# A change to a kernel

A Trainium2 kernel in raw Bass. Each change is traced through the code before it is run; then its result is given, and at the end why.

## The inputs

From the reference program:

~~~python
kernel_name = 'mk_prb_d1_jaxref_r4_b90430'
_drawn_inputs = setup_inputs
def setup_inputs(seed: int=0):
    np.random.seed(seed)
    _w = jnp.asarray
    def _L0_attn_setup():
        import jax, jax.numpy as jnp
        import numpy as np
        B, S, D, H = (4, 512, 256, 16)
        DH = D // H
        key = jax.random.key(seed)
        ks = jax.random.split(key, 9)
        sc = 0.02
        return {'x': jax.random.normal(ks[0], (B, S, D), jnp.float32), 'WQ': jax.random.normal(ks[1], (D, D), jnp.float32) * sc, 'bQ': jax.random.normal(ks[2], (D,), jnp.float32) * sc, 'WK': jax.random.normal(ks[3], (D, D), jnp.float32) * sc, 'bK': jax.random.normal(ks[4], (D,), jnp.float32) * sc, 'WV': jax.random.normal(ks[5], (D, D), jnp.float32) * sc, 'bV': jax.random.normal(ks[6], (D,), jnp.float32) * sc, 'WO': jax.random.normal(ks[7], (DH, D), jnp.float32) * sc, 'bO': jax.random.normal(ks[8], (D,), jnp.float32) * sc}
    _L0_attn_in = _L0_attn_setup()
    def _L0_ffn_setup():
        import jax, jax.numpy as jnp
        import numpy as np
        LORA_DIM = 16
        LORA_TOKEN_INDEX = 1
        B, S, D, H = (4, 512, 256, 1024)
        key = jax.random.key(seed)
        ks = jax.random.split(key, 6)
        x = jax.random.normal(ks[0], (B, S, D), dtype=jnp.float32)
        W1 = jax.random.normal(ks[1], (H, D), dtype=jnp.float32) * 0.02
        b1 = jnp.zeros((H,), dtype=jnp.float32)
        W2 = jax.random.normal(ks[2], (D, H), dtype=jnp.float32) * 0.02
        b2 = jnp.zeros((D,), dtype=jnp.float32)
        scale = jnp.asarray(0.001, dtype=jnp.float32)
        return {'x': x, 'W1': W1, 'b1': b1, 'W2': W2, 'b2': b2, 'scale': scale}
    _L0_ffn_in = _L0_ffn_setup()
    _d = {'L0_attn_x': _L0_attn_in['x'], 'L0_attn_WQ': _L0_attn_in['WQ'], 'L0_attn_bQ': _L0_attn_in['bQ'], 'L0_attn_WK': _L0_attn_in['WK'], 'L0_attn_bK': _L0_attn_in['bK'], 'L0_attn_WV': _L0_attn_in['WV'], 'L0_attn_bV': _L0_attn_in['bV'], 'L0_attn_WO': _L0_attn_in['WO'], 'L0_attn_bO': _L0_attn_in['bO'], 'L0_ffn_W1': _L0_ffn_in['W1'], 'L0_ffn_b1': _L0_ffn_in['b1'], 'L0_ffn_W2': _L0_ffn_in['W2'], 'L0_ffn_b2': _L0_ffn_in['b2'], 'L0_ffn_scale': _L0_ffn_in['scale']}
    _x0 = _d['L0_attn_x']
    _d['L0_attn_x'] = jax.random.normal(jax.random.fold_in(jax.random.key(seed), 1), (4, 2048, 256), dtype=_x0.dtype)
    del _x0
    return _d
def setup_inputs(seed=0):
    import zlib
    import numpy as np
    out = dict(_drawn_inputs(seed))
    spreads = {'L0_ffn_b1': (0.0, 0.8), 'L0_ffn_b2': (0.0, 0.318)}
    factors = {'L0_attn_WQ': 8.0,
     'L0_attn_bQ': 8.0,
     'L0_attn_WK': 8.0,
     'L0_attn_bK': 64.0,
     'L0_attn_WV': 8.0,
     'L0_attn_bV': 8.0,
     'L0_attn_WO': 6.253}
    for name, (base, spread) in spreads.items():
        noise = np.random.default_rng([zlib.crc32(name.encode()), seed]).standard_normal(out[name].shape)
        drawn = base * np.exp(spread * noise) if base else spread * noise
        out[name] = jnp.asarray(drawn.astype(out[name].dtype))
    for name, factor in factors.items():
        out[name] = (out[name] * factor).astype(out[name].dtype)
    return out
~~~

## The kernel

This version passes the check below. Parts that the changes do not touch are left out, as marked.

~~~python
from contextlib import ExitStack
import concourse.bass as bass
from concourse import mybir
from concourse.alu_op_type import AluOpType as ALU
ACT = mybir.ActivationFunctionType
AX = mybir.AxisListType
F32 = mybir.dt.float32
BF16 = mybir.dt.bfloat16
F32R = mybir.dt.float32r
P = 128
B, S, D, H = 4, 2048, 256, 16
DH = D // H
HID = 1024
TOK = B * S
KD = D // P
CH = 512
CB = S // CH
NCH = TOK // CH
TT = CH // P
GH = 4
QUADS = B * H // GH
QB = H // GH
KT = S // P
# ... lines 24 to 37 left out
RANKS = 4
# ... lines 39 to 63 left out
NA = len(full_units(*SETS[0]))
# ... lines 65 to 91 left out
class Forecast:
# ... lines 93 to 113 left out
    def spread(self, n):
# ... lines 115 to 118 left out
        for job, c in zip(cycle, cost):
            at = (spent + c / 2) / sum(cost) * sum(room)
            while passed + room[s] <= at:
                passed, s = passed + room[s], s + 1
            spent += c
            if job[1] < QUADS:
                self.maxima.append(job)
                self.due.append(GH * (NS * n + s + (at - passed) / room[s]))
# ... lines 127 to 178 left out
    def lay(self):
# ... lines 180 to 228 left out
        else:
# ... lines 230 to 243 left out
            elif job[0] == "sum":
                self.rest += [(("out", job[1], half), self.act + 0.11) for half in range(2)]
# ... lines 246 to 258 left out
def maxima_products(pe, pair, q, k, unit):
    for h, t, k0, keys, _, at in MAXIMA[unit]:
        cuts = [0] + [k1 for k1 in range(1, keys) if (at + k1) % CH == 0] + [keys]
        for k1, k2 in zip(cuts, cuts[1:]):
            w = k2 - k1
            for r in range(0, P, COLS):
                ins = pe.matmul(pair[r:r + COLS, at + k1:at + k1 + w], q[0:KROWS, h, t * P + r:t * P + r + COLS],
                                k[0:KROWS, h, k0 + k1:k0 + k1 + w], start=True, stop=True)
    return ins
def maxima_readers(nc, bank, mx, mask, unit):
    for h, t, k0, keys, slot, at in MAXIMA[unit]:
        to = mx[:, maximum_at(h, t), slot:slot + 1]
        piece = bank[:, at:at + keys]
        if k0 + keys < (t + 1) * P:
            ins = nc.vector.tensor_reduce(to, piece, AX.X, ALU.max)
        else:
            ins = nc.vector.tensor_tensor_reduce(out=piece, in0=piece, in1=mask[:, MW - keys:MW], scale=1.0,
                                                 scalar=NEG, op0=ALU.add, op1=ALU.max, accum_out=to)
    return ins
QK_LOADS = [(w, i) for w in range(2) for i in range(len(TERMS))]
def load_rows(sp, qk_scr, n, buffers, w, i):
    dst, loaded = buffers[w], buffers[2]
    rows = qk_scr[w].rearrange("s b (g h d) t -> s (b g) d h t", g=QB, d=DH)
    sp.dma_start(dst[DH * i:DH * (i + 1), :, :], rows[TERMS[i][w], n]).then_inc(loaded, 16)
# ... lines 283 to 293 left out
LAG = 2
XT = LAG + 1
HT = HID // P
OUT_LAG = 2
GB = 3
UNITS_IN = [[2, 3] * (HT // 2), [2, 3] * (HT // 2 - 1) + [2, NA - 37]]
def front(nc, shared, x, weights, qk_scr, v_scr, lt_scr, y_scr, m_scr):
# ... lines 301 to 304 left out
    with ExitStack() as ctx:
        sb = lambda name, shape, dt=F32: ctx.enter_context(nc.sbuf_tensor(name, shape, dt))
        sem = lambda name: ctx.enter_context(nc.semaphore(name))
        w_sb = sb("w_sb", [P, 3, KD, D])
        wh = sb("wh", [P, 2, KD, D], F32R)
        wl = sb("wl", [P, 2, KD, D], F32R)
        b_in = sb("b_in", [P, 2, 2])
        b_sb = sb("b_sb", [P, 2, 2])
        bv_sb = sb("bv_sb", [P, D])
        b1c = sb("b1c", [P, HT])
        scale_c = sb("scale_c", [P, 1])
        x_in = sb("x_in", [P, 2, TT, D])
        xn = shared["mask"][:].rearrange("p (t d) -> p t d", d=D)
        xnT = sb("xnT", [P, KD, CH])
        xh = sb("xh", [P, XT, KD, CH], F32R)
        xl = sb("xl", [P, XT, KD, CH], F32R)
# ... lines 321 to 330 left out
        even = sb("even", [P, 2 * RANKS, D])
        odd = sb("odd", [P, KD, 2 * RANKS])
        eff1 = sb("eff1", [P, KD, HID])
        eh = sb("eh", [P, KD, HID], F32R)
        el = sb("el", [P, KD, HID], F32R)
        eff2 = sb("eff2", [P, HT, D])
        e2h = sb("e2h", [P, HT, D], F32R)
        e2l = sb("e2l", [P, HT, D], F32R)
# ... lines 339 to 341 left out
        y = sb("y", [P, TT, D])
# ... lines 343 to 345 left out
        psT = ctx.enter_context(nc.psum_tensor("psT", [P, KD, CH], F32))
# ... lines 347 to 349 left out
        psVY = [ctx.enter_context(nc.psum_tensor(f"psVY{k}", [P, 2, D], F32)) for k in range(2)]
        w_loaded = sem("w_loaded")
        b_loaded = sem("b_loaded")
        x_loaded = [sem(f"x_loaded{u}") for u in range(2)]
        own1_loaded = sem("own1_loaded")
        own2_loaded = sem("own2_loaded")
        wh_ready = sem("wh_ready")
        wl_ready = sem("wl_ready")
        xl_ready = sem("xl_ready")
        rows1_ready = sem("rows1_ready")
        eh_ready = sem("eh_ready")
        y_loaded = sem("y_loaded")
        const_ready = sem("const_ready")
        bias_ready = sem("bias_ready")
        stat_step = sem("stat_step")
        var_ready = sem("var_ready")
        std_ready = sem("std_ready")
        rstd_ready = sem("rstd_ready")
        xn_ready = sem("xn_ready")
        lt_stored = sem("lt_stored")
        even_loaded = sem("even_loaded")
        odd_ready = sem("odd_ready")
        eff1_ready = sem("eff1_ready")
        eff2_ready = sem("eff2_ready")
        xT_ready = sem("xT_ready")
        xh_ready = sem("xh_ready")
        xnT_ready = sem("xnT_ready")
        qk_ready = sem("qk_ready")
        qk_out = sem("qk_out")
        hi_ready = sem("hi_ready")
        rest_ready = sem("rest_ready")
        mid_ready = sem("mid_ready")
        low_ready = sem("low_ready")
        v_ready = sem("v_ready")
        v_out = sem("v_out")
        h_ready = sem("h_ready")
        g_ready = sem("g_ready")
        gh_ready = sem("gh_ready")
        gl_ready = sem("gl_ready")
        rows2_ready = sem("rows2_ready")
        e2h_ready = sem("e2h_ready")
        g_used = sem("g_used")
        yT_out = sem("yT_out")
        y_made = sem("y_made")
        mask_ready = sem("mask_ready")
        y_ready = sem("y_ready")
        set_up = sem("set_up")
        unit_ready = sem("unit_ready")
        unit_done = sem("unit_done")
        negm_turned = sem("negm_turned")
        m_step = sem("m_step0")
        W_DMAS = 3
        B_DMAS = 2 + 1 + 1 + 1
        SLOTS_ALL = range(NCH + LAG)
        GROUP0_SLOT = 8
        def units_in(i, place):
            if i < NCH:
                return range(0)
            counts = UNITS_IN[0] + UNITS_IN[1]
            at = HT * (i - NCH) + place
            return range(sum(counts[:at]), sum(counts[:at + 1]))
        with nc.Block() as block:
            @block.sync
            def _(sp):
                def load_x(m):
                    b, c = divmod(m, CB)
                    if m >= 2:
                        sp.wait_ge(xn_ready, m - 1)
                    sp.dma_start(x_in[:, m % 2], x[b, c * CH:(c + 1) * CH, :].rearrange("(t p) d -> p t d", p=P)).then_inc(x_loaded[m % 2], 16)
                def load_biases():
                    for k, bias in enumerate((bQ, bK)):
                        sp.dma_start(b_in[:, k], bias.rearrange("(g p) -> p g", p=P), allow_slow_non_contiguous=True).then_inc(b_loaded, 16)
                    sp.dma_start(scale_c[:], scale.broadcast_to([P, 1])).then_inc(b_loaded, 16)
                    sp.dma_start(bv_sb[:, :], bV.rearrange("(a n) -> a n", a=1).broadcast_to([P, D])).then_inc(b_loaded, 16)
                    sp.dma_start(b1c[:], b1.rearrange("(c p) -> p c", p=P), allow_slow_non_contiguous=True).then_inc(b_loaded, 16)
                def load_own1(b):
                    if b >= 1:
                        sp.wait_ge(eff1_ready, b)
                    sp.dma_start(eff1[:], W1T.rearrange("(c p) h -> p c h", p=P)).then_inc(own1_loaded, 16)
                def load_own2(b):
                    if b >= 1:
                        sp.wait_ge(eff2_ready, b)
                    sp.dma_start(eff2[:], W2T.rearrange("(c p) o -> p c o", p=P)).then_inc(own2_loaded, 16)
                def first_rows(b):
# ... lines 434 to 436 left out
                    if b >= 1:
                        sp.wait_ge(rows2_ready, b)
                    sp.dma_start(even[:], lt_scr[b].rearrange("(i two) d -> two i d", two=2)[0:1].broadcast_to([P, 2 * RANKS, D])
                                 ).then_inc(even_loaded, 16)
# ... lines 441 to 445 left out
                def store_qkv(m):
# ... lines 447 to 451 left out
                    sp.wait_ge(v_out, 2 * m + 2)
# ... lines 453 to 467 left out
                for i in SLOTS_ALL:
                    if 0 <= i - LAG:
                        load_y(i - LAG)
# ... lines 471 to 485 left out
                    if 0 <= i - LAG:
                        store_y(i - LAG)
            @block.gpsimd
            def _(pool):
                nc.gpsimd.memset(ident[:], 0.0).then_inc(const_ready, 1)
                nc.gpsimd.memset(shared["ones"][:], 1.0).then_inc(const_ready, 1)
                pool.wait_ge(const_ready, 2)
                nc.gpsimd.affine_select(out=ident[:], in_=ident[:], compare_op=ALU.not_equal, fill=1.0, base=0,
                                        pattern=[[-1, P]], channel_multiplier=1).then_inc(const_ready, 1)
                nc.gpsimd.memset(vp[:, :, :, :, DH:DH + 1], 1.0).then_inc(const_ready, 1)
                def scaled_rows(b):
                    pool.wait_ge(b_loaded, 16 * B_DMAS)
                    pool.wait_ge(xnT_ready, CB * b + 1)
                    if b >= 1:
                        pool.wait_ge(rows2_ready, b)
                    nc.gpsimd.tensor_scalar(odd[:], xnT[:, :, 2:2 + LORA:2], scale_c[:, 0:1], None, ALU.mult).then_inc(odd_ready, 1)
                def norm(m):
                    u = m % 2
                    pool.wait_ge(rstd_ready, m + 1)
                    if m >= 1:
                        pool.wait_ge(xT_ready, m)
                    if m % CB == 1:
                        pool.wait_ge(lt_stored, 16 * (m // CB + 1))
                    for t in range(TT):
                        ins = nc.gpsimd.tensor_scalar(xn[:, t], x_in[:, u, t], nmean[:, u, t:t + 1], rstd[:, u, t:t + 1], ALU.add, ALU.mult)
                    ins.then_inc(xn_ready, 1)
                def high(m):
                    if m >= 1:
                        pool.wait_ge(qk_stored, 16 * 4 * m)
                    for k in range(4):
                        pool.wait_ge(qk_out, 4 * m + k + 1)
                        nc.gpsimd.tensor_scalar(parts[:, k, 0], qk32[:, k], 1.0, 0.0, ALU.mult, ALU.add).then_inc(hi_ready, 1)
                        if k == 0 and 2 <= m + 1 < NCH:
                            norm(m + 1)
                def high_hidden(m):
                    for k in range(HT):
                        j = HT * m + k
                        pool.wait_ge(g_ready, j + 1)
# ... lines 524 to 529 stand in the diff
                    nc.gpsimd.memset(shared["mask"][:], 0.0).then_inc(mask_ready, 1)
                    pool.wait_ge(mask_ready, 1)
                    nc.gpsimd.affine_select(out=shared["mask"][:, 2 * CH - P:], in_=shared["mask"][:, 2 * CH - P:], compare_op=ALU.is_ge,
                                            fill=NEG, base=0, pattern=[[-1, P]], channel_multiplier=1).then_inc(mask_ready, 1)
# ... lines 534 to 540 stand in the diff
                    if i < NCH and i % CB == 0:
# ... lines 542 to 547 stand in the diff
                    act.dma_start(w_sb[:, k], w.rearrange("(c p) n -> p c n", p=P)).then_inc(w_loaded, 16)
                def table(function):
                    nc.scalar.activation(warm[:, 1:2], warm[:, 0:1], function)
                def biases():
                    act.wait_ge(b_loaded, 16 * B_DMAS)
                    nc.scalar.activation(b_sb[:, 0], b_in[:, 0], ACT.Identity, scale=0.25).then_inc(bias_ready, 1)
                    nc.scalar.activation(b_sb[:, 1], b_in[:, 1], ACT.Identity).then_inc(bias_ready, 1)
                    act.wait_ge(bias_ready, 2)
                def high_weights():
                    act.wait_ge(w_loaded, 16 * W_DMAS)
                    nc.scalar.activation(wh[:], w_sb[:, 0:2], ACT.Identity).then_inc(wh_ready, 1)
                def high_own(b):
                    act.wait_ge(rows1_ready, b + 1)
                    if b >= 1:
                        act.wait_ge(h_ready, HT * CB * b)
                    nc.scalar.activation(eh[:], eff1[:], ACT.Identity).then_inc(eh_ready, 1)
                def root(m):
                    u = m % 2
                    act.wait_ge(var_ready, m + 1)
                    nc.scalar.activation(std[:, u], veps[:, u], ACT.Sqrt).then_inc(std_ready, 1)
                def high_turned(m):
                    act.wait_ge(xT_ready, m + 1)
                    if m >= XT:
                        act.wait_ge(h_ready, HT * (m - XT + 1))
                    nc.scalar.activation(xh[:, m % XT], psT[:], ACT.Identity).then_inc(xh_ready, 1)
                def turned(m):
                    act.wait_ge(xl_ready, m + 1)
                    if m >= 1:
                        act.wait_ge(v_ready, 2 * m)
                    if m % CB == 1:
                        act.wait_ge(odd_ready, m // CB + 1)
                    nc.scalar.activation(xnT[:], psT[:], ACT.Identity).then_inc(xnT_ready, 1)
                def out(m):
                    for k in range(5):
                        if k == 2 and m % CB == 1:
                            high_own(m // CB)
                        if k == 2 and m == 0:
                            high_turned(1)
                        if k == 4 and m == 0:
                            turned(1)
                        if k < 4:
                            act.wait_ge(qk_ready, 4 * m + k + 1)
                            if m >= 1:
                                act.wait_ge(low_ready, 4 * m - 3 + k)
                            nc.scalar.activation(qk32[:, k], psQK[:, k % 2], ACT.Identity, bias=b_sb[:, k // 2, k % 2:k % 2 + 1],
                                                 scale=0.25 if k < 2 else 1.0).then_inc(qk_out, 1)
                        if k == 0 and 2 <= m + 1 < NCH:
                            root(m + 1)
                        if k > 0:
                            act.wait_ge(rest_ready, 4 * m + k)
                            nc.scalar.activation(parts[:, k - 1, 1], qk32[:, k - 1], ACT.Copy).then_inc(mid_ready, 1)
                def high_output(b):
                    act.wait_ge(rows2_ready, b + 1)
                    if b >= 1:
                        act.wait_ge(g_used, HT * CB * b)
                    nc.scalar.activation(e2h[:], eff2[:], ACT.Identity).then_inc(e2h_ready, 1)
                def turned_output(m):
                    act.wait_ge(g_used, HT * (m + 1))
                    if m == 0:
                        act.wait_ge(wl_ready, 1)
                    else:
                        act.wait_ge(y_made, 2 * m)
                    for half in range(2):
                        nc.scalar.activation(yT[:, half], psVY[half][:].rearrange("p t d -> p (t d)"), ACT.Identity).then_inc(yT_out, 1)
                def gelu(m):
                    for k in range(HT):
                        j = HT * m + k
                        act.wait_ge(h_ready, j + 1)
# ... lines 616 to 622 stand in the diff
                root(0)
                high_weights()
                high_turned(0)
                root(1)
# ... lines 627 to 642 stand in the diff
            def _(pe):
                pe.wait_ge(const_ready, 4)
                def turn(m):
                    pe.wait_ge(xn_ready, m + 1)
                    if m >= 1:
                        pe.wait_ge(xnT_ready, m)
                    for d in range(KD):
                        for t in range(TT):
                            ins = pe.transpose(psT[:, d, t * P:(t + 1) * P], xn[:, t, d * P:(d + 1) * P], ident[:])
                    ins.then_inc(xT_ready, 1)
                def in_parts(to, high, low, u, low_parts=0):
                    terms = [(w[:, d], xh[:, u, d]) for d in range(KD) for w in (high, low)] + [(high[:, d], xl[:, u, d]) for d in range(KD)]
                    for k, (w, xs) in enumerate(terms):
                        if k == 2 * KD and low_parts:
                            pe.wait_ge(xl_ready, low_parts)
                        ins = pe.matmul(to, w, xs, start=k == 0, stop=k == len(terms) - 1)
                    return ins
                def projections(m):
                    u = m % XT
                    if m == 0:
                        pe.wait_ge(wl_ready, 1)
                    pe.wait_ge(xh_ready, m + 1)
                    for k in range(4):
                        if k == 2 and m == 0:
                            turn(1)
                        if 4 * m + k >= 2:
                            pe.wait_ge(qk_out, 4 * m + k - 1)
                        at = slice((k % 2) * P, (k % 2 + 1) * P)
                        ins = in_parts(psQK[:, k % 2], wh[:, k // 2, :, at], wl[:, k // 2, :, at], u, m + 1 if k == 0 else 0)
                        ins.then_inc(qk_ready, 1)
# ... lines 673 to 679 stand in the diff
                            for t in range(k - 1, k + 1):
                                for d in range(KD):
                                    ins = pe.matmul(psVY[half][:, t % 2], xnT[:, d, t * P:(t + 1) * P], w_sb[:, 2, d],
                                                    start=d == 0, stop=d == KD - 1)
                            ins.then_inc(v_ready, 1)
                    if 2 <= m + 1 < NCH:
                        turn(m + 1)
                def first_maxima(i, place):
                    for k in units_in(i, place):
                        if k == 0:
                            pe.wait_ge(shared["qk_loaded0"], QKD)
                            pe.wait_ge(xnT_ready, NCH)
                            pe.wait_ge(qk_out, 4 * NCH)
                        if k >= 2:
                            pe.wait_ge(unit_done, k - 1)
                        maxima_products(pe, units[k % 2], qs0, ks0, k).then_inc(unit_ready, 1)
                def turn_maxima():
                    pe.wait_ge(unit_done, NA)
                    pe.wait_ge(negm_ready, 1)
                    pe.transpose(units[NA % 2][:, 0:P], negm[:], ident[:]).then_inc(negm_turned, 1)
                def hidden(m, k):
                    b, u, j = m // CB, m % XT, HT * m + k
                    if j >= 2:
                        pe.wait_ge(g_ready, j - 1)
                    if m % CB == 0 and k == 0:
                        pe.wait_ge(eff1_ready, b + 1)
                    at = slice(k * P, (k + 1) * P)
                    in_parts(psH[k % 2][:], eh[:, :, at], el[:, :, at], u).then_inc(h_ready, 1)
                def outputs(m, k):
                    b, j = m // CB, HT * m + k
                    if k == 0 and m % CB == 0:
                        pe.wait_ge(eff2_ready, b + 1)
                    for half in range(2):
# ... lines 713 to 719 stand in the diff
                            if i == 0 and half == 0:
                                pe.wait_ge(gh_ready, j + 1)
                            if i == 2 and half == 0:
                                pe.wait_ge(gl_ready, j + 1)
                            ins = pe.matmul(to, w[:, k, at], part[:, j % GB], start=k == 0 and i == 0, stop=k == HT - 1 and i == len(terms) - 1)
                    ins.then_inc(g_used, 1)
                def feed(m):
                    for k in range(HT + OUT_LAG):
                        if k < HT:
                            hidden(m, k)
                            first_maxima(m + LAG, k)
                        if k >= OUT_LAG:
                            outputs(m, k - OUT_LAG)
                def turn_back(m):
                    for half in range(2):
                        pe.wait_ge(yT_out, 2 * m + 2)
                        if m + LAG < NCH:
                            pe.wait_ge(v_out, 2 * (m + LAG) + half + 1)
                        for t in range(2 * half, 2 * half + 2):
                            for o in range(2):
                                ins = pe.transpose(psVY[half][:, t % 2, o * P:(o + 1) * P], yT[:, o, t * P:(t + 1) * P], ident[:])
                        ins.then_inc(y_made, 1)
                        if m == NCH - 1 and half == 0:
# ... lines 743 to 752 stand in the diff
            def _(dve):
                def statistics(m):
                    u = m % 2
                    dve.wait_ge(x_loaded[u], 16 * (m // 2 + 1))
                    for t in range(TT):
                        ins = nc.vector.bn_stats(stats[:, u, t], x_in[:, u, t])
                    ins.then_inc(stat_step, 1)
                    dve.wait_ge(stat_step, 3 * m + 1)
                    for t in range(TT):
                        ins = nc.vector.bn_aggr(mv[:, u, t], stats[:, u, t])
                    ins.then_inc(stat_step, 1)
                    dve.wait_ge(stat_step, 3 * m + 2)
                    if m >= 2:
                        dve.wait_ge(xn_ready, m - 1)
                    nc.vector.tensor_scalar(veps[:, u], mv[:, u, :, 1], EPS, None, ALU.add).then_inc(var_ready, 1)
                    nc.vector.tensor_scalar(nmean[:, u], mv[:, u, :, 0], -1.0, None, ALU.mult).then_inc(stat_step, 1)
                def inverse(m):
                    u = m % 2
                    dve.wait_ge(std_ready, m + 1)
                    dve.wait_ge(stat_step, 3 * m + 3)
                    nc.vector.reciprocal(rstd[:, u], std[:, u]).then_inc(rstd_ready, 1)
                def split(m):
                    for k in range(5):
                        if k == 2 and m % CB == 1:
                            low_own(m // CB)
                        if k == 2 and m == 0:
                            low_turned(1)
                        if k == 3 and m + 2 < NCH:
                            statistics(m + 2)
                        if k < 4:
                            dve.wait_ge(hi_ready, 4 * m + k + 1)
                            if m >= 1:
                                dve.wait_ge(low_ready, 4 * m - 3 + k)
                            nc.vector.tensor_tensor(qk32[:, k], qk32[:, k], parts[:, k, 0], ALU.subtract).then_inc(rest_ready, 1)
                        if k == 0 and 2 <= m + 1 < NCH:
# ... lines 788 to 793 left out
                def values(m, half):
                    if half == 0 and m >= 1:
                        dve.wait_ge(v_stored, 16 * QB * m)
                    dve.wait_ge(v_ready, 2 * m + half + 1)
                    for t in range(2 * half, 2 * half + 2):
                        ins = nc.vector.tensor_tensor(vp[:, :, t, :, 0:DH], psVY[half][:, t % 2].rearrange("p (g h w) -> p g h w", g=QB, h=GH),
                                                      bv_sb[:].rearrange("p (g h w) -> p g h w", g=QB, h=GH), ALU.add)
                    ins.then_inc(v_out, 1)
# ... lines 802 to 808 left out
                def maxima_in_parts():
                    dve.wait_ge(negm_turned, 1)
                    rows = units[NA % 2][0:GH * KT, 0:P]
                    nc.vector.tensor_copy(mparts[:, 0], rows).then_inc(m_step, 1)
                    dve.wait_ge(m_step, 1)
                    nc.vector.tensor_tensor(mrest[:], rows, mparts[:, 0], ALU.subtract).then_inc(m_step, 1)
# ... lines 815 to 818 left out
                def low_hidden(m):
                    b = (m + LAG) // CB
                    own = m + LAG < NCH and (m + LAG) % CB == 1
                    for k in range(HT):
                        j = HT * m + k
                        first_maxima(m + LAG, k)
                        dve.wait_ge(gh_ready, j + 1)
                        if j >= GB:
                            dve.wait_ge(g_used, j - GB + 1)
                        nc.vector.tensor_tensor(gl[:, j % GB], g[:, k % 2], gh[:, j % GB], ALU.subtract).then_inc(gl_ready, 1)
                        if own:
                            own_output(b, k)
                def finish(m):
# ... lines 832 to 834 left out
                    for half in range(2):
                        if m == NCH - 1 and half == 1:
                            maxima_in_parts()
                        dve.wait_ge(y_made, 2 * m + half + 1)
                        rows = slice(2 * half, 2 * half + 2)
                        nc.vector.tensor_tensor(y[:, rows], psVY[half][:], y[:, rows], ALU.add).then_inc(y_ready, 1)
# ... lines 841 to 844 left out
                def low_turned(m):
                    dve.wait_ge(xh_ready, m + 1)
                    if m >= XT:
                        dve.wait_ge(h_ready, HT * (m - XT + 1))
                    nc.vector.tensor_tensor(xl[:, m % XT], psT[:], xh[:, m % XT], ALU.subtract).then_inc(xl_ready, 1)
                def own_hidden(b):
                    dve.wait_ge(own1_loaded, 16 * (b + 1))
                    dve.wait_ge(even_loaded, 16 * (b + 1))
                    dve.wait_ge(odd_ready, b + 1)
                    for c in range(KD):
                        for i in range(RANKS):
                            at = slice(D * i, D * (i + 1))
                            ins = nc.vector.scalar_tensor_tensor(eff1[:, c, at], even[:, i], odd[:, c, i:i + 1], eff1[:, c, at], ALU.mult, ALU.add)
                    ins.then_inc(rows1_ready, 1)
                def low_own(b):
                    dve.wait_ge(rows1_ready, b + 1)
                    dve.wait_ge(eh_ready, b + 1)
                    if b >= 1:
                        dve.wait_ge(h_ready, HT * CB * b)
                    nc.vector.tensor_tensor(el[:], eff1[:], eh[:], ALU.subtract).then_inc(eff1_ready, 1)
                def own_output(b, k):
                    if k == 0:
                        dve.wait_ge(own2_loaded, 16 * (b + 1))
                    for i in range(RANKS):
                        at = slice(D // RANKS * i, D // RANKS * (i + 1))
                        ins = nc.vector.scalar_tensor_tensor(eff2[:, k, at], even[:, RANKS + i, k // KD::RANKS],
                                                             odd[:, k % KD, RANKS + i:RANKS + i + 1], eff2[:, k, at], ALU.mult, ALU.add)
                    if k == HT - 1:
                        ins.then_inc(rows2_ready, 1)
                def low_output(b):
                    dve.wait_ge(rows2_ready, b + 1)
                    dve.wait_ge(e2h_ready, b + 1)
                    if b >= 1:
                        dve.wait_ge(g_used, HT * CB * b)
                    nc.vector.tensor_tensor(e2l[:], eff2[:], e2h[:], ALU.subtract).then_inc(eff2_ready, 1)
                nc.vector.memset(mx[:], NEG).then_inc(set_up, 1)
                nc.vector.memset(negm[:], 0.0).then_inc(set_up, 1)
                nc.vector.memset(warm[:], 1.0).then_inc(set_up, 1)
                dve.wait_ge(set_up, 3)
                dve.wait_ge(const_ready, 4)
                statistics(0)
                inverse(0)
                statistics(1)
                low_weights()
                low_turned(0)
# ... lines 890 to 910 stand in the diff
    ident, mask, mx, negm = shared["ident"], shared["mask"], shared["mx"], shared["negm"]
    m_stored, m_landed, negm_ready = shared["m_stored"], shared["m_landed"], shared["negm_ready"]
    WO, bO, b2 = weights
    with ExitStack() as ctx:
        sb = lambda name, shape, dt=F32: ctx.enter_context(nc.sbuf_tensor(name, shape, dt))
        sem = lambda name: ctx.enter_context(nc.semaphore(name))
        mrow = sb("mrow", [GH * KT, P])
        mrest = sb("mrest", [GH * KT, P])
        mparts = sb("mparts", [GH * KT, PARTS, P], BF16)
        qs = [shared["qs0"]] + [sb(f"qs{u}", [KMAX, GH, S], BF16) for u in range(1, 3)]
        ks = [shared["ks0"]] + [sb(f"ks{u}", [KMAX, GH, S], BF16) for u in range(1, 3)]
        vq = [sb(f"vq{u}", [P, KT, GH, VW]) for u in range(3)]
        pr = [[sb(f"pr{p}{v}", [P, 2, CH]) for v in range(PRS)] for p in range(2)]
        zt = [sb(f"zt{v}", [P, CH]) for v in range(2)]
        zw = [sb(f"zw{v}", [P, TT, GH, VW]) for v in range(2)]
        rl = [sb(f"rl{v}", [P, TT, GH]) for v in range(2)]
        zn = sb("zn", [P, TT, GH, DH])
        z2 = sb("z2", [P, TT, 2, DH])
        z1 = sb("z1", [P, TT, DH])
        zs = [sb(f"zs{v}", [P, KT, COLS]) for v in range(2)]
        zp = sb("zp", [P, TT, OUT_ROWS], BF16)
        zl = sb("zl", [P, TT, ROWS])
        zT = sb("zT", [P, CH], BF16)
        identb = sb("identb", [P, P], BF16)
        w_in = sb("w_in", [ROWS, D])
        wp = sb("wp", [ROWS, PARTS, D], BF16)
        wo = sb("wo", [P, D], BF16)
        fs = [sb(f"fs{v}", [P, 2, D]) for v in range(2)]
        y = [sb(f"yo{u}", [P, TT, D]) for u in range(4)]
        sc = [ctx.enter_context(nc.psum_tensor(f"sc{k}", [P, CH], F32)) for k in range(3)]
        ring = [ctx.enter_context(nc.psum_tensor(f"ring{k}", [P, MW], F32)) for k in range(RING)]
        pv = ctx.enter_context(nc.psum_tensor("pv", [P, CH], F32))
        qk_loaded = [shared["qk_loaded0"]] + [sem(f"qk_loaded{u}") for u in range(1, 3)]
        v_loaded = [sem(f"v_loaded{u}") for u in range(3)]
        ones_landed = [shared["ones_landed0"]] + [sem(f"ones_landed{u}") for u in range(1, 3)]
# ... lines 946 to 970 left out
        with nc.Block() as block:
# ... lines 972 to 1038 left out
            def _(pool):
# ... lines 1040 to 1046 left out
                def split(n, w):
# ... lines 1048 to 1050 left out
                    nc.gpsimd.tensor_scalar(mparts[:, 0], mrow[:], 1.0, 0.0, ALU.mult, ALU.add).then_inc(m_step, 1)
# ... lines 1052 to 1054 left out
                    nc.gpsimd.tensor_scalar(mparts[:, 1], mrest[:], 1.0, 0.0, ALU.mult, ALU.add).then_inc(m_step, 1)
                    pool.wait_ge(m_step, 3 * j + 3)
                    nc.gpsimd.tensor_tensor(mparts[:, 2], mrest[:], mparts[:, 1], ALU.subtract).then_inc(m_split, 1)
                def add_heads(n, c):
# ... lines 1059 to 1064 left out
                    nc.gpsimd.tensor_tensor(zn[:], zr[:, :, :, 0:DH], rl[g % 2][:].unsqueeze(3).broadcast_to([P, TT, GH, DH]), ALU.mult).then_inc(z_step, 1)
                    pool.wait_ge(z_step, 3 * g + 1)
                    nc.gpsimd.tensor_tensor(z2[:], zn[:, :, 0:2], zn[:, :, 2:4], ALU.add).then_inc(z_step, 1)
                    pool.wait_ge(z_step, 3 * g + 2)
                    nc.gpsimd.tensor_tensor(z1[:], z2[:, :, 0], z2[:, :, 1], ALU.add).then_inc(z_step, 1)
                    pool.wait_ge(z_step, 3 * g + 3)
                    if part == 0:
                        if b >= 2:
                            pool.wait_ge(p_step, 4 * (CB * (b - 2) + c + 1))
                        nc.gpsimd.tensor_scalar(to, z1[:], 1.0, 0.0, ALU.mult, ALU.add).then_inc(z_added, 1)
                    else:
                        nc.gpsimd.tensor_tensor(to, z1[:], to, ALU.add).then_inc(z_added, 1)
                def sum_in_parts(m):
# ... lines 1078 to 1084 left out
                    nc.gpsimd.tensor_scalar(block(0), z.unsqueeze(2).broadcast_to([P, TT, ALIKE[0], ROWS]), 1.0, 0.0, ALU.mult, ALU.add).then_inc(p_step, 1)
# ... lines 1086 to 1088 left out
                    nc.gpsimd.tensor_scalar(block(1), zl[:].unsqueeze(2).broadcast_to([P, TT, ALIKE[1], ROWS]), 1.0, 0.0, ALU.mult, ALU.add).then_inc(p_step, 1)
                    pool.wait_ge(p_step, 4 * m + 3)
                    nc.gpsimd.tensor_tensor(zp[:, :, ends[2]:ends[3]], zl[:], zp[:, :, ends[1]:ends[1] + ROWS], ALU.subtract).then_inc(p_step, 1)
                def split_wo():
                    pool.wait_ge(wo_loaded, 16 * 3)
                    nc.gpsimd.tensor_scalar(wp[:, 0], w_in[:], 1.0, 0.0, ALU.mult, ALU.add).then_inc(wo_step, 1)
# ... lines 1095 to 1097 left out
                    nc.gpsimd.tensor_scalar(wp[:, 1], w_in[:], 1.0, 0.0, ALU.mult, ALU.add).then_inc(wo_step, 1)
                    pool.wait_ge(wo_step, 3)
                    nc.gpsimd.tensor_tensor(wp[:, 2], w_in[:], wp[:, 1], ALU.subtract).then_inc(wo_step, 1)
                def add_out(m, half):
                    rows = slice(2 * half, 2 * half + 2)
                    pool.wait_ge(sc_done, SC["out", m, half] + 1)
                    pool.wait_ge(y_loaded[m % 4], 16 * (m // 4 + 1))
                    nc.gpsimd.tensor_tensor(y[m % 4][:, rows], fs[half][:], y[m % 4][:, rows], ALU.add).then_inc(y_added, 1)
                nc.gpsimd.tensor_scalar(identb[:], ident[:], 1.0, 0.0, ALU.mult, ALU.add).then_inc(ident_cast, 1)
# ... lines 1107 to 1127 left out
            def _(act):
# ... lines 1129 to 1156 left out
                def heads_out(m, half):
                    i = SC["out", m, half]
                    act.wait_ge(sc_ready, i + 1)
                    if m >= 1:
                        act.wait_ge(y_added, 2 * (m - 1) + half + 1)
                    nc.scalar.activation(fs[half][:].rearrange("p t d -> p (t d)"), sc[i % 3][:], ACT.Copy).then_inc(sc_done, 1)
# ... lines 1163 to 1167 left out
            def _(pe):
# ... lines 1169 to 1239 left out
                def heads_out(m, half):
                    to = score_bank(("out", m, half))
                    pe.wait_ge(sc_done, SC["sum", m] + 1)
                    pe.wait_ge(wo_placed, 16 * len(OUT_TERMS))
                    for t in range(2):
                        for r in range(0, P, COLS):
                            at = (2 * half + t) * P + r
                            ins = pe.matmul(to[r:r + COLS, D * t:D * (t + 1)], zT[0:OUT_ROWS, at:at + COLS], wo[0:OUT_ROWS], start=True, stop=True)
# ... lines 1248 to 1281 left out
def program(nc, x, WQ, bQ, WK, bK, WV, bV, WO, bO, W1T, b1, W2T, b2, scale, out):
    scr = lambda name, shape, dt=F32: nc.dram_tensor(name, shape, dt, kind="Internal").ap()
    qk_scr = scr("qk_scr", [2, PARTS, B, D, S], BF16)
    v_scr = scr("v_scr", [B, QB, P, KT, GH * VW])
    lt_scr = scr("lt_scr", [B, LORA, D])
    y_scr = scr("y_scr", [NCH, P, TT, D])
# ... lines 1288 to 1290 left out
        sem = lambda name: ctx.enter_context(nc.semaphore(name))
# ... lines 1292 to 1301 left out
def kernel(**inputs):
# ... lines 1303 to 1317 left out
    out = nc.dram_tensor("out_y", (B, S, D), F32, kind="ExternalOutput").ap()
# ... lines 1319 to 1321 left out
~~~

## The check

Each version is built for the chip and then run in the instruction-level simulator with its race detector on. The run must end, and the outputs must be finite and agree with the reference within bounds. A version can fail by a data race, a semaphore race, a deadlock, NaN or inf, wrong values, a read of memory that it has not written, or a refusal by the build. The simulator fills memory that was never written with NaN and refuses most reads of bytes that still belong to an earlier tile. The race detector takes semaphore waits and drains, with what follows from them, as order. Queue order serves between TensorE's matmuls and transposes, except in the row-tile case below; on another engine it does not order a compute instruction's write after an earlier compute instruction's read, whatever the distance. It also counts as data races, when nothing orders them, two engines on one PSUM bank and 32-partition quadrant, reads included; two matmuls from different row tiles of one tiling mode into one bank and quadrant; and two Pool instructions in which different Q7 cores both read or both write the same 16 partitions, the cores being counted from each operand's start partition. A wait on an engine's compute instruction covers its earlier compute instructions. Most reads of SBUF or PSUM bytes last written under another tensor's name are refused, padding included.

## Change 1, to the kernel above

~~~diff
--- before.py
+++ after.py
@@ -524,6 +524,16 @@
                         if j >= GB:
                             pool.wait_ge(g_used, j - GB + 1)
                         nc.gpsimd.tensor_scalar(gh[:, j % GB], g[:, k % 2], 1.0, 0.0, ALU.mult, ALU.add).then_inc(gh_ready, 1)
+                def first_own_output():
+                    pool.wait_ge(own2_loaded, 16)
+                    pool.wait_ge(even_loaded, 16)
+                    pool.wait_ge(odd_ready, 1)
+                    for k in range(HT):
+                        for i in range(RANKS):
+                            at = slice(D // RANKS * i, D // RANKS * (i + 1))
+                            ins = nc.gpsimd.scalar_tensor_tensor(eff2[:, k, at], even[:, RANKS + i, k // KD::RANKS],
+                                                                 odd[:, k % KD, RANKS + i:RANKS + i + 1], eff2[:, k, at], ALU.mult, ALU.add)
+                    ins.then_inc(rows2_ready, 1)
                 def make_mask():
                     pool.wait_ge(xT_ready, NCH)
                     pool.wait_ge(lt_stored, 16 * B)
@@ -534,7 +544,7 @@
                 norm(0)
                 norm(1)
                 for i in SLOTS_ALL:
-                    if 0 <= i - LAG:
+                    if 0 < i - LAG:
                         high_hidden(i - LAG)
                     if i == NCH - 1:
                         make_mask()
@@ -542,6 +552,10 @@
                         scaled_rows(i // CB)
                     if i < NCH:
                         high(i)
+                    if i == 1:
+                        first_own_output()
+                    if i == LAG:
+                        high_hidden(0)
             @block.scalar
             def _(act):
                 for k, w in enumerate((WQ, WK, WV)):
@@ -616,7 +630,7 @@
                         if j >= 2:
                             act.wait_ge(gl_ready, j - 1)
                         nc.scalar.activation(g[:, k % 2], psH[k % 2][:], ACT.Gelu, bias=b1c[:, k:k + 1]).then_inc(g_ready, 1)
-                        if k == 1 and m + LAG < NCH:
+                        if k == 1 and LAG < m + LAG < NCH:
                             turned(m + LAG)
                 act.wait_ge(set_up, 3)
                 table(ACT.Sqrt)
@@ -627,16 +641,23 @@
                 turned(0)
                 biases()
                 for i in SLOTS_ALL:
-                    if 0 <= i - LAG:
+                    if 0 < i - LAG:
                         gelu(i - LAG)
                         turned_output(i - LAG)
                     if i < NCH:
                         out(i)
-                    if i < NCH and i % CB == 1:
+                    if CB <= i < NCH and i % CB == 1:
                         high_output(i // CB)
                     if 2 <= i + 1 < NCH:
                         high_turned(i + 1)
-                    if 0 <= i + 1 - LAG < NCH:
+                    if i + 1 == LAG:
+                        turned(LAG)
+                    if i == LAG:
+                        high_output(0)
+                        table(ACT.Gelu)
+                        gelu(0)
+                        turned_output(0)
+                    if 0 < i + 1 - LAG < NCH and i != LAG:
                         table(ACT.Gelu)
                 table(ACT.Exp)
             @block.tensor
@@ -673,7 +694,7 @@
                         if k % 2 == 1:
                             half = k // 2
                             pe.wait_ge(xnT_ready, m + 1)
-                            if m >= LAG:
+                            if m > LAG:
                                 pe.wait_ge(yT_out, 2 * (m - LAG) + half + 1)
                             elif m >= 1:
                                 pe.wait_ge(v_out, 2 * (m - 1) + half + 1)
@@ -713,7 +734,7 @@
                         if k == 0 and m >= 1:
                             pe.wait_ge(y_ready, 2 * (m - 1) + half + 1)
                         elif k == 0:
-                            pe.wait_ge(v_out, 2 * (LAG - 1) + half + 1)
+                            pe.wait_ge(v_out, 2 * LAG + half + 1)
                         to, at = psVY[half][:].rearrange("p t d -> p (t d)"), slice(half * P, (half + 1) * P)
                         terms = [(e2h, gh), (e2l, gh), (e2h, gl)]
                         for i, (w, part) in enumerate(terms):
@@ -743,10 +764,12 @@
                             turn_maxima()
                 turn(0)
                 for i in SLOTS_ALL:
-                    if 0 <= i - LAG:
+                    if 0 < i - LAG:
                         feed(i - LAG)
                     if i < NCH:
                         projections(i)
+                    if i == LAG:
+                        feed(0)
                     if 0 <= i - LAG:
                         turn_back(i - LAG)
             @block.vector
@@ -890,21 +913,21 @@
                 inverse(1)
                 dve.wait_ge(b_loaded, 16 * B_DMAS)
                 for i in SLOTS_ALL:
-                    if 0 <= i - LAG:
+                    if 0 < i - LAG:
                         low_hidden(i - LAG)
-                    if i == 1:
-                        for k in range(HT):
-                            own_output(0, k)
                     if i == NCH:
                         dve.wait_ge(mask_ready, 2)
                     if i < NCH:
                         split(i)
-                    if i < NCH and i % CB == 1:
+                    if CB <= i < NCH and i % CB == 1:
                         low_output(i // CB)
                     if 2 <= i + 1 < NCH:
                         low_turned(i + 1)
                     if i < NCH and i % CB == 0:
                         own_hidden(i // CB)
+                    if i == LAG:
+                        low_output(0)
+                        low_hidden(0)
                     if 0 <= i - LAG:
                         finish(i - LAG)
 def attend(nc, shared, weights, qk_scr, v_scr, m_scr, y_scr, out):
~~~

### Trace

1. The diff, hunk by hunk.
- Pool, new `first_own_output()`: in-place `scalar_tensor_tensor` on `eff2`, reading `even` and `odd`, incrementing `rows2_ready`.
- Pool loop: `high_hidden(0)` moves from before `high(2)` to after it; `first_own_output()` is placed at the end of slot 1.
- ACT `gelu`: `turned(2)` is no longer called inside `gelu(0)`.
- ACT loop: `turned(2)` goes to the end of slot 1; `high_output(0)`, the Gelu table, `gelu(0)` and `turned_output(0)` go to the end of slot 2.
- PE `projections`: chunk 2 waits on `v_out` instead of `yT_out` for `psVY`.
- PE `outputs`: chunk 0 waits on `v_out` one chunk later.
- PE loop: `feed(0)` goes after `projections(2)`.
- DVE loop: `own_output(0, k)` is removed; `low_output(0)` and `low_hidden(0)` go to the end of slot 2, before `finish(0)`.

Constants: NCH = 4 * 4 = 16, CB = 4, HT = 1024 / 128 = 8, LAG = 2, XT = 3, RANKS = 4.

2. The new Pool instruction. At k = 7, i = 3, `at` is 192:256, 64 wide; `even[:, 7, 3::4]` gives 64 of 256 elements; `odd[:, 1, 7:8]` is [P, 1]. The shapes agree, and all operands are in SBUF, so the PSUM ban on Pool is not met. The Trainium skill does not say whether Pool takes this opcode form; nothing printed refuses it. Each core works its own 16 partitions from start partition 0 in every operand, and the 32 outputs are disjoint columns, so no cross-core read of a previous Pool write arises. `odd` was written by Pool in `scaled_rows(0)`, and `pool.wait_ge(odd_ready, 1)` covers it. `even` and `eff2` come by DMA, with waits for 16 on each one's semaphore. Initial bytes close.

3. Do the readers of chunk 0's `eff2` still wait? `high_output(0)` has `act.wait_ge(rows2_ready, b + 1)`, that is 1, and `low_output(0)` has the same plus `e2h_ready` 1. Only the last of the 32 Pool instructions increments `rows2_ready`, and a wait on it covers the earlier ones. Later `rows2_ready` increments are DVE's, in `low_hidden(3)` at k = 7, since (3 + 2) % 4 == 1; value 2 comes from there. The count is kept.

4. What did the old `rows2_ready` carry besides? It came from DVE after `own_hidden(0)`, so SP's reload of `even`, with `sp.wait_ge(rows2_ready, b)` at b = 1, also covered DVE's reads of `even[:, i]`. The increment is now Pool's, and `first_own_output()` does not itself wait for DVE's reads. Whether another order remains depends partly on left-out lines 434 to 436. The same question holds for `scaled_rows(1)` writing `odd`, though its `xnT_ready` wait for 5 passes through ACT work that follows DVE's splits. Both belong to batch 1, after slot 2; their weight depends on whether the run gets there.

5. `psVY` around chunk 2. `projections(2)`: `m > LAG` is false, so PE waits `v_out` for 2 * 1 + half + 1 = 3 + half, meaning `values(1, half)` has read the bank. `feed(0)` then overwrites it: `outputs(0, 0)` waits `v_out` for 5 + half, `values(2, half)` read. `projections(3)` comes after `feed(1)` and waits `yT_out` for 3 + half, which is `turned_output(1)`. `turn_back(0)` waits `yT_out` 2 and `v_out` 5 + half. `outputs(1, 0)` waits `y_ready` 1 + half. Each handover of the two banks is held.

6. `xnT` and `psT`. `turned(2)` at the end of ACT slot 1 waits `xl_ready` 3 (DVE's `low_turned(2)`, slot 1) and `v_ready` 4 (PE's `projections(1)`). 2 % 4 is not 1, so `odd_ready` is not needed again. Then `turn(3)` inside `projections(2)` waits `xn_ready` 4 and `xnT_ready` 3. `norm(3)` is in `high(2)` at k = 0 and is reached without `high_hidden(0)`. So `turn(3)` can be performed and `xT_ready` reaches 4.

7. ACT slot 2 by hand. The order is `out(2)`, then `if 2 <= i + 1 < NCH: high_turned(i + 1)`, which is `high_turned(3)`, then the `if i == LAG` block with `high_output(0)`, table, `gelu(0)`, `turned_output(0)`. `high_turned(3)` writes `xh[:, 0]`, chunk 0's place in the three. Its lines: `act.wait_ge(xT_ready, 4)`, then `if m >= XT: act.wait_ge(h_ready, HT * (m - XT + 1))`. With m = 3 and XT = 3 the branch is taken and the value is 8 * 1 = 8. Can `h_ready` reach 8 before ACT reaches `gelu(0)`?

8. The only incrementer of `h_ready` is `hidden`, one per call. PE slot 2: `projections(2)`, then `feed(0)`.
- k = 0: j = 0, waits `eff1_ready` 1, given by `low_own(0)` within `split(1)`; `h_ready` becomes 1.
- k = 1: j = 1, no `g_ready` wait; `h_ready` becomes 2.
- k = 2: j = 2, `pe.wait_ge(g_ready, j - 1)` asks for 1.
`g_ready` is incremented only in `gelu`, whose first call is now `gelu(0)`, behind `high_turned(3)` on ACT. PE holds at `g_ready >= 1` with `h_ready` at 2; ACT holds at `h_ready >= 8`. Neither wait can be met.

9. Could something else let one of them go? `first_maxima(2, k)` between the hidden calls is an empty range since i < NCH. The double buffering of `psH` allows only two hidden tiles ahead, as counted. In the version before, `gelu(0)` stood at the head of slot 2, ahead of `high_turned(3)`, so eight `g_ready` increments fed PE and `h_ready` reached 8 before that wait. The cycle is new and independent of timing.

10. DVE shows the same shape. Slot 2: `split(2)`, then `low_turned(3)`, which waits `xh_ready` 4 and `h_ready` 8, and only afterwards `low_output(0)` and `low_hidden(0)`. `low_hidden(0)` gives `gl_ready`, which `gelu(0)` needs from j = 2 (`act.wait_ge(gl_ready, j - 1)`), and `low_output(0)` gives `eff2_ready`, which `outputs(0, 0)` needs. So even apart from ACT's order, DVE alone would close a second cycle.

11. Does anything fail before that point? Slots 0 and 1 change only by Pool's `eff2` work (step 2) and the early `turned(2)` (step 6), both held by waits. Step 4's question of cover concerns reloads for batch 1; SP's exact placement is in left-out lines, so a fault there is only possible and does not rank above the cycle. Pool's `high_hidden(0)` after `high(2)` merely waits `g_ready` 1 as well.

12. Weighing: the certain fault is the ring ACT `high_turned(3)` on `h_ready` 8, PE `hidden(0, 2)` on `g_ready` 1, ACT `gelu(0)` behind the first. It holds on every schedule, in slot 2. The batch 1 question on `even` and `odd` is met later if at all, and the Pool opcode is a small build risk. The forecast is that the run stops in slot 2 with the engines waiting on each other.

Verdict before the run: it deadlocks (chance of passing: 2 in 100).

### Result

The version was refused by the build.

~~~text
ValueError: I-462: Engine Pool is invalid for TensorScalarPtr instruction. Must be DVE. A scalar_tensor_tensor runs only on the Vector engine (DVE), and the compiler refuses the program. Use nc.vector.scalar_tensor_tensor
  line 1323, in program: front(nc, shared, x, (WQ, bQ, WK, bK, WV, bV, W1T, b1, W2T, scale), qk_scr, v_scr, lt_scr, y_scr, m_scr)
  line 488, in front: @block.gpsimd
  line 556, in _: first_own_output()
  line 534, in first_own_output: ins = nc.gpsimd.scalar_tensor_tensor(eff2[:, k, at], even[:, RANKS + i, k // KD::RANKS],
~~~

## Trying a fix

I-462 refuses `nc.gpsimd.scalar_tensor_tensor` in `first_own_output`: this form runs only on DVE. Step 2 judged shapes and left the opcode open. Pool already runs `tensor_scalar` with a pointer scalar and `tensor_tensor`, so product and addition must be separate, ordered by waits. `yT` can hold half the 2048 products per partition: its own first write follows `rows2_ready`, and `turned_output(0)` waits for `wl_ready`, so the spare use waits for that too. Waiting for `rows1_ready` makes explicit the cover that step 4 asks about. The build hid steps 7 to 10: `high_turned(3)` and `low_turned(3)` wait for `h_ready` 8 ahead of `gelu(0)` and `low_hidden(0)`. They must follow them; `high_turned(2)` must still precede `turned(2)`.

~~~diff
--- before.py
+++ after.py
@@ -529,10 +529,20 @@
                     pool.wait_ge(even_loaded, 16)
                     pool.wait_ge(odd_ready, 1)
-                    for k in range(HT):
-                        for i in range(RANKS):
-                            at = slice(D // RANKS * i, D // RANKS * (i + 1))
-                            ins = nc.gpsimd.scalar_tensor_tensor(eff2[:, k, at], even[:, RANKS + i, k // KD::RANKS],
-                                                                 odd[:, k % KD, RANKS + i:RANKS + i + 1], eff2[:, k, at], ALU.mult, ALU.add)
-                    ins.then_inc(rows2_ready, 1)
+                    pool.wait_ge(wl_ready, 1)
+                    pool.wait_ge(rows1_ready, 1)
+                    n = HT // 2
+                    product = yT[:, 0:2].rearrange("p s (k d) -> p (s k) d", d=D)
+                    for r in range(2):
+                        if r == 1:
+                            pool.wait_ge(const_ready, 6)
+                        for k in range(n * r, n * (r + 1)):
+                            for i in range(RANKS):
+                                at = slice(D // RANKS * i, D // RANKS * (i + 1))
+                                ins = nc.gpsimd.tensor_scalar(product[:, k % n, at], even[:, RANKS + i, k // KD::RANKS],
+                                                              odd[:, k % KD, RANKS + i:RANKS + i + 1], None, ALU.mult)
+                        ins.then_inc(const_ready, 1)
+                        pool.wait_ge(const_ready, 5 + 2 * r)
+                        rows = slice(n * r, n * (r + 1))
+                        nc.gpsimd.tensor_tensor(eff2[:, rows], product, eff2[:, rows], ALU.add).then_inc(rows2_ready if r == 1 else const_ready, 1)
                 def make_mask():
                     pool.wait_ge(xT_ready, NCH)
@@ -649,8 +659,4 @@
                     if CB <= i < NCH and i % CB == 1:
                         high_output(i // CB)
-                    if 2 <= i + 1 < NCH:
-                        high_turned(i + 1)
-                    if i + 1 == LAG:
-                        turned(LAG)
                     if i == LAG:
                         high_output(0)
@@ -658,4 +664,8 @@
                         gelu(0)
                         turned_output(0)
+                    if 2 <= i + 1 < NCH:
+                        high_turned(i + 1)
+                    if i + 1 == LAG:
+                        turned(LAG)
                     if 0 < i + 1 - LAG < NCH and i != LAG:
                         table(ACT.Gelu)
@@ -922,11 +932,11 @@
                     if CB <= i < NCH and i % CB == 1:
                         low_output(i // CB)
+                    if i == LAG:
+                        low_output(0)
+                        low_hidden(0)
                     if 2 <= i + 1 < NCH:
                         low_turned(i + 1)
                     if i < NCH and i % CB == 0:
                         own_hidden(i // CB)
-                    if i == LAG:
-                        low_output(0)
-                        low_hidden(0)
                     if 0 <= i - LAG:
                         finish(i - LAG)
~~~

Both Pool forms already stand in the passing kernel, and `const_ready` rises from 4 to 7 by Pool increments ordered after the first four. `rows2_ready` still gains one. With the two turns moved, `gelu(0)` and `low_hidden(0)` feed all eight hidden tiles before either turn waits for `h_ready` 8. The risks are the left-out declaration of `yT` and the left-out place of `load_own2(1)`, which now gets `eff2_ready` 1 only in slot 2. A pass is somewhat more likely than not. Chance of passing: 66 in 100.

The patched version passed the check.

The run confirms that the patched version builds and passes the check; it was not run on a chip. The patch cures the fault. It gives up the fused instruction and `high_turned(3)` ahead of `gelu(0)`. No run tested the moved calls, or the waits for `wl_ready` and `rows1_ready`, alone. Step 4 did not miss the question of cover; it named it. The declaration of `yT` and the place of `load_own2(1)` are in left-out lines; the size of `yT` is inferred from its uses.

## Why change 1 failed

The deciding rule comes from the message: `scalar_tensor_tensor` belongs to DVE alone. The builder raises while it traces the Pool block, so no wait is ever executed. Before the change the same arithmetic was issued as `nc.vector.scalar_tensor_tensor` in `own_output(0, k)`, which the rule allows.

On a chip. The build refuses this version, so no program exists and nothing reaches a chip.

The trace in hindsight. Step 2 went wrong: "nothing printed refuses it" takes the absence of a refusal for permission, and step 12 then ranks the opcode as "a small build risk". The printed code gave warning: the printed `scalar_tensor_tensor` calls outside the new function stand on `nc.vector`, in `own_hidden` and `own_output`, while the printed Pool blocks compute with `tensor_tensor` and `tensor_scalar`. That pattern is a strong hint, not proof; the rule itself comes from the message. A refusal by the build precedes any deadlock in the run, so step 11, which finds nothing failing before slot 2, and the verdict are wrong as well. The "only" in step 11 is also too strong: `high_output(0)`, `low_output(0)` and the eight `own_output(0, k)` calls leave slot 1 too.

Steps 7, 8 and 10 hold on recount: `h_ready` stops at 2 against 8. The patched version reorders those calls on ACT and DVE and its run ends, but the old order was never run in a version that builds. Step 4's doubt about DVE's reads of `even` is not shown as a fault: the patched version orders Pool's increment after them by a wait for `rows1_ready`.

To carry over. When a change moves an instruction to another engine, settle first that the engine accepts that very instruction, before tracing waits. Here `scalar_tensor_tensor` is refused on Pool, while a `tensor_scalar` with a per-partition scalar, as in `norm`, and a `tensor_tensor` after it are accepted.
